# A change to a kernel

A Trainium2 kernel in raw Bass. Each change is traced through the code before it is run; then its result is given, and at the end why.

## The inputs

From the reference program:

~~~python
kernel_name = 'mk_macaron_d1_jaxref_r8_949e32'
~~~

The reference program's inputs, by name, type and shape:

~~~text
L0_attn_x: float32 [1, 2048, 128]
L0_attn_W_attn: float32 [128, 384]
L0_attn_b_attn: float32 [384]
L0_attn_W_proj: float32 [128, 128]
L0_attn_b_proj: float32 [128]
L0_ffn_wqkv: float32 [2, 128, 1536]
L0_ffn_q_scale: float32 [2, 64]
L0_ffn_k_scale: float32 [2, 64]
L0_ffn_wo: float32 [2, 512, 128]
L0_ffn_ln_g: float32 [2, 128]
L0_ffn_ln_b: float32 [2, 128]
L0_ffn_w1: float32 [2, 128, 682]
L0_ffn_b1: float32 [2, 682]
L0_ffn_w2: float32 [2, 341, 128]
L0_ffn_b2: float32 [2, 128]
~~~

## The kernel

This version passes the check below. Parts that the changes do not touch are left out, as marked.

~~~python
from contextlib import ExitStack
import numpy as np
import concourse.bass as bass
from concourse import mybir
F32 = mybir.dt.float32
F32R = mybir.dt.float32r
BF16 = mybir.dt.bfloat16
ALU = mybir.AluOpType
ACT = mybir.ActivationFunctionType
AX_X = mybir.AxisListType.X
P = 128
T = 2048
C = 128
NT = T // P
# ... lines 15 to 23 left out
H2, D2 = 16, 8
SLOT = 32
NG = 4
HG = H2 // NG
NQ = T // 512
MROW = 24
def past(eng, sem, value):
    if isinstance(value, int) and value <= 0:
        return
    eng.wait_ge(sem, value)
# ... lines 34 to 45 left out
def ln_vector(dve, nc, K, S, n):
    for i in range(NT):
        nc.vector.bn_stats(K.st6[:, i, :], K.x[:, i, :]).then_inc(S["ln_stat"], 1)
    dve.wait_ge(S["ln_stat"], 16 * (n + 1))
    for i in range(NT):
        nc.vector.bn_aggr(K.mv[:, i, :], K.st6[:, i, :]).then_inc(S["ln_aggr"], 1)
    dve.wait_ge(S["ln_aggr"], 16 * (n + 1))
    nc.vector.tensor_scalar(K.vare[:, :], K.mv[:, :, 1], LN_EPS, None, ALU.add).then_inc(S["ln_var"], 1)
    dve.wait_ge(S["ln_sd"], n + 1)
    nc.vector.reciprocal(K.rstd[:, :], K.sd[:, :]).then_inc(S["ln_rstd"], 1)
    dve.wait_ge(S["ln_rstd"], n + 1)
    for i in range(NT):
        nc.vector.tensor_scalar(K.y[:, i, :], K.x[:, i, :], K.mv[:, i, 0:1], K.rstd_at(i),
                                ALU.subtract, ALU.mult).then_inc(S["ln_y"], 1)
# ... lines 60 to 64 left out
        def sb(name, shape, dt=F32):
            return stack.enter_context(nc.sbuf_tensor(name, shape, dt))
        self.x = sb("x_tok", [P, NT, C])
        self.y = sb("y_tok", [P, NT, C])
        self.ident = sb("ident", [P, P])
# ... lines 70 to 77 left out
def ffn_block(nc, K, S, dram, which):
    with ExitStack() as stack:
        def sb(name, shape, dt=F32):
            return stack.enter_context(nc.sbuf_tensor(f"{name}_{which}", shape, dt))
# ... lines 82 to 117 left out
        ps = stack.enter_context(nc.psum_tensor(f"ps_{which}", [P, 8, 512], F32))
# ... lines 119 to 121 left out
        kt = qkt[:, 2 * INNER:].rearrange("p (b s t) -> p b s t", s=2, b=INNER // P)
        yT = sS[:, :]
# ... lines 124 to 134 left out
        def _(sp):
# ... lines 136 to 162 left out
            def exchange():
                for out, src in ((st[1:P, 0, 1], st[0:P - 1, 1, 1]), (st[0:1, 0, 1, 1:], st[P - 1:P, 1, 1, :NT - 1]),
                                 (st[0:P - 1, 1, 0], st[1:P, 0, 0]), (st[P - 1:P, 1, 0, :NT - 1], st[0:1, 0, 0, 1:])):
                    sp.dma_start(out, src).then_inc(S["exchanged"], 16)
            if which == 0:
                sp.dma_start(K.x[:, :, :], dram["x"].rearrange("(i p) c -> p i c", p=P)).then_inc(S["x_in"], 16)
                sp.dma_start(K.ident[:, :], dram["ident"]).then_inc(S["consts"], 16)
# ... lines 170 to 175 left out
            for l in range(DEPTH):
# ... lines 177 to 182 left out
                for i, p in tiles(sp):
                    past(sp, S["pv"], 16 * L + i - 1)
                    sp.dma_start(vs[:, p], v[:, i + 1]).then_inc(S["v_stage"][p], 16)
                    own, before = (slice(64, P), slice(0, 64)) if p else (slice(0, 64), slice(64, P))
                    sp.dma_start(ve[own, p], v[0:64, i + 1]).then_inc(S["v_stage"][p], 16)
                    sp.dma_start(ve[before, p], v[64:P, i]).then_inc(S["v_stage"][p], 16)
# ... lines 189 to 198 left out
        def _(pool):
# ... lines 200 to 203 left out
            for l in range(DEPTH):
# ... lines 205 to 207 left out
                for g in groups(pool):
                    pool.wait_ge(S["inv_norm"], 4 * L + g + 1)
                    for j in range(4):
                        i, p = 4 * g + j, j % 2
                        nc.gpsimd.tensor_tensor(
# ... lines 213 to 215 left out
                            ALU.mult).then_inc(S["unit"], 1)
                        pool.wait_ge(S["unit"], 16 * L + i + 1)
# ... lines 218 to 225 left out
        def _(dve):
            dve.wait_ge(S["x_in"], 16)
            dve.wait_ge(S["consts"], 32 + 16 * which)
            if which == 0:
                nc.vector.tensor_copy(K.identb[:, :], K.ident[:, :]).then_inc(S["const_b"], 1)
# ... lines 231 to 234 left out
            for l in range(DEPTH):
                L = DEPTH * which + l
                nc.vector.memset(yT[C // 2:C, 0:1], 0.0).then_inc(S["first_zero"], 1)
                dve.wait_ge(S["w_qkv"], 48 * (L + 1))
                for g in groups(dve):
                    for j in range(4):
                        i, p = 4 * g + j, j % 2
                        dve.wait_ge(S["squares"], 16 * L + i + 1)
                        nc.vector.tensor_reduce(ss[:, i], sq[:, p].rearrange("p (h d) -> p h d", d=DH),
                                                AX_X, ALU.add).then_inc(S["sumsq"], 1)
# ... lines 245 to 250 left out
                    four = slice(4 * g, 4 * g + 4) if isinstance(g, int) else bass.ds(4 * g, 4)
# ... lines 252 to 258 left out
                    nc.vector.tensor_scalar(ss[:, four], nrm4[:, :, :], 1.0, None, ALU.mult).then_inc(S["inv_norm"], 1)
                def rotate(i, p):
# ... lines 261 to 272 left out
                    nc.vector.tensor_tensor(qk2[:, p], ta[:, p], tb[:, :], ALU.add).then_inc(S["rot"], 1)
# ... lines 274 to 294 left out
                def add_attn(i):
                    dve.wait_ge(S["wo_mm"], 16 * L + i + 1)
                    nc.vector.tensor_tensor(K.y[:, i], K.y[:, i], ps[:, 0, 0:C], ALU.add).then_inc(S["y_attn"], 1)
# ... lines 298 to 313 left out
                if l == 0:
                    dve.wait_ge(S["st_set"], 2 * (which + 1))
                    nc.vector.bn_stats(st[0:1, 0, 1, 0, :], zrow[:, 0:C // 2]).then_inc(S["st_first"], 1)
# ... lines 317 to 330 left out
                nc.vector.tensor_scalar(vareh[:, :, :], mvh[:, :, :, 1], LN_EPS, None, ALU.add).then_inc(S["h_var"], 1)
# ... lines 332 to 342 left out
                def add_mlp(g):
                    dve.wait_ge(S["w2_mm"], 4 * L + g + 1)
                    yg = K.y[:, 4 * g:4 * g + 4].rearrange("p i c -> p (i c)")
                    nc.vector.tensor_tensor(yg, yg, ps[:, 4 + g % 2, :], ALU.add).then_inc(S["y_mlp"], 1)
# ... lines 347 to 352 left out
                for g in range(NT // 4):
# ... lines 354 to 356 left out
                    for c, (_, hc) in enumerate(CH):
                        u = NC_ * g + c
                        dve.wait_ge(S["gelu"], 12 * L + u + 1)
                        nc.vector.scalar_tensor_tensor(
                            out=hid[0:hc, g % 2, c, :], in0=ps[0:hc, 2 * (u % 2), :], scalar=b1[0:hc, c:c + 1],
                            in1=gel[0:hc, u % 2, :], op0=ALU.add, op1=ALU.mult).then_inc(S["gate"], 1)
# ... lines 363 to 366 left out
            nc.vector.scalar_tensor_tensor(
                out=K.x[:, :, :].rearrange("p i c -> p (i c)"), in0=K.y[:, :, :].rearrange("p i c -> p (i c)"),
                scalar=0.5, in1=K.x[:, :, :].rearrange("p i c -> p (i c)"),
                op0=ALU.mult, op1=ALU.add).then_inc(S["x_ffn"], 1)
        @block.scalar
        def _(act):
            ln_scalar(act, nc, K, S, 2 * which)
            for l in range(DEPTH):
                L = DEPTH * which + l
                def out_y(g):
                    n = 512 if g + 1 < NT // 4 else 511
                    act.wait_ge(S["tp"], 4 * L + g + 1)
                    nc.scalar.copy(yT[0:64, 512 * g:512 * g + 512], ps[0:64, 6 + g % 2, :]).then_inc(S["ht"], 1)
                    nc.scalar.copy(yT[64:P, 512 * g + 1:512 * g + 1 + n], ps[64:P, 6 + g % 2, 0:n]).then_inc(S["ht"], 1)
                def out_qkv(g):
# ... lines 382 to 389 left out
                    four = slice(4 * g, 4 * g + 4) if isinstance(g, int) else bass.ds(4 * g, 4)
                    act.wait_ge(S["sumsq"], 16 * L + 4 * g + 4)
                    nc.scalar.activation(nrm[:, four], ss[:, four], ACT.Sqrt).then_inc(S["norms"], 1)
# ... lines 393 to 400 left out
                def out_turned(i, p, z):
                    act.wait_ge(S["tq" if z == 0 else "tk"], 16 * L + i + 1)
                    past(act, S["scores"], 16 * L + i)
                    nc.scalar.copy(kt[:, :, p, :] if z else qt[:, p], ps[:, z].rearrange("p (c t) -> p c t", t=P)
                                   ).then_inc(S["qt" if z == 0 else "kt"], 1)
                def out_pt(i, p):
                    act.wait_ge(S["ptr"], 16 * L + i + 1)
                    past(act, S["pv"], 16 * L + i)
                    nc.scalar.copy(pt[:, :, :], ps[:, 4:6].rearrange("p b (h t) -> p (b h) t", t=P)).then_inc(S["pt"], 1)
                def out_ot(i):
                    act.wait_ge(S["otr"], 16 * L + i + 1)
                    past(act, S["wo_mm"], 16 * L + i)
                    nc.scalar.copy(oT[:, :, :], ps[:, 0].rearrange("p (b t) -> p b t", t=P)).then_inc(S["ot"], 1)
                def exps(i, p):
                    act.wait_ge(S["less_max"], 16 * L + i + 1)
                    nc.scalar.activation(prob[:, p], prob[:, p], ACT.Exp).then_inc(S["exps"], 1)
# ... lines 417 to 459 left out
        def _(pe):
            pe.wait_ge(S["const_b"], 2 + which)
            for l in range(DEPTH):
                L = DEPTH * which + l
                def turn(L, g):
                    if L % DEPTH == 0:
                        pe.wait_ge(S["ln_y"], 32 * which + 4 * (g + 1))
                    else:
                        pe.wait_ge(S["y_mlp"], 4 * (L - 1) + g + 1)
                        pe.wait_ge(S["hT"], 8 * L)
                    past(pe, S["ht"], 8 * L + 2 * (g - 1))
                    for j in range(4):
                        mm = nc.tensor.transpose(ps[:, 6 + g % 2, j * P:(j + 1) * P], K.y[:, 4 * g + j], K.ident[:, :])
                    mm.then_inc(S["tp"], 1)
                def project(i):
                    p = i % 2
                    pe.wait_ge(S["ht"], 8 * L + 2 * (i // 4 + 1))
                    past(pe, S["qk_out"], 16 * L + i - 1)
                    past(pe, S["squares"], 16 * L + i - 1)
                    past(pe, S["v_out"], 16 * L + i - 1)
                    for z in range(3):
                        bank = 2 * p + z if z < 2 else 4 + p
                        mm = nc.tensor.matmul(ps[:, bank, :], yT[:, P * i:P * (i + 1)],
                                              wqkv[:, INNER * z:INNER * (z + 1)], start=True, stop=True)
                    mm.then_inc(S["qkv"], 1)
# ... lines 485 to 496 left out
                def turn_k(i, p):
                    pe.wait_ge(S["rot"], 16 * L + i + 1)
                    past(pe, S["kt"], 16 * L + i)
                    for b in range(4):
                        mm = nc.tensor.transpose(ps[:, 1, b * P:(b + 1) * P],
                                                 qk2[:, p, (4 + b) * P:(5 + b) * P], K.ident[:, :])
                    mm.then_inc(S["tk"], 1)
                def turn_q(i, p):
                    past(pe, S["qt"], 16 * L + i)
                    past(pe, S["y_attn"], 16 * L + i - 2)
                    for b in range(4):
                        mm = nc.tensor.transpose(ps[:, 0, b * P:(b + 1) * P], qk2[:, p, b * P:(b + 1) * P],
                                                 K.ident[:, :])
                    mm.then_inc(S["tq"], 1)
                def score(i, p):
# ... lines 512 to 515 left out
                    for b in range(2):
                        nc.tensor.matmul(
                            ps[:, 2 + b].rearrange("p (h k) -> p h k", k=P), K.identb[:, :],
                            mask[:, variant].rearrange("p (o k) -> p o k", o=1).broadcast_to((P, 4, P)),
# ... lines 520 to 530 left out
                def turn_p(i, p):
                    pe.wait_ge(S["exps"], 16 * L + i + 1)
                    past(pe, S["pt"], 16 * L + i)
                    for h in range(HEADS):
                        mm = nc.tensor.transpose(ps[:, 4 + h // 4, (h % 4) * P:(h % 4 + 1) * P],
                                                 prob[:, p, h, :], K.ident[:, :])
                    mm.then_inc(S["ptr"], 1)
                def weigh(i, p, heads, v_staged):
                    if heads[0] == 0:
                        pe.wait_ge(S["pt"], 16 * L + i + 1)
                        pe.wait_ge(S["v_stage"][p], v_staged)
                        past(pe, S["o_norm"], 16 * L + i)
                    for h in heads:
                        out = o_bank(ps)[:, h // 4, h % 4, :]
                        s = 4 * (h % 2) + h // 2
                        nc.tensor.matmul(out[0:64], pt[:, s, 0:64], ve[:, p, h, :], start=True, stop=True)
                        mm = nc.tensor.matmul(out[64:P], pt[:, s, 64:P], vs[:, p, h, :], start=True, stop=True)
                    if heads[-1] == HEADS - 1:
                        mm.then_inc(S["pv"], 1)
                def turn_o(i, q_out):
                    pe.wait_ge(S["o_norm"], 16 * L + i + 1)
                    pe.wait_ge(S["qt"], q_out)
                    for b in range(4):
                        mm = nc.tensor.transpose(ps[:, 0, b * P:(b + 1) * P], ot[:, b * P:(b + 1) * P], K.ident[:, :])
                    mm.then_inc(S["otr"], 1)
                def output(i):
                    pe.wait_ge(S["ot"], 16 * L + i + 1)
                    for b in range(4):
                        mm = nc.tensor.matmul(ps[:, 0, 0:C], oT[:, b, :], wo[:, b, :], start=(b == 0), stop=(b == 3))
                    mm.then_inc(S["wo_mm"], 1)
                def step(i, p, v_staged):
# ... lines 562 to 572 left out
                    if not static or 1 <= i <= NT:
                        weigh(i - 1, 1 - p, range(0, 4), v_staged)
                    if not static or i + 1 < NT:
                        turn_q(i + 1, 1 - p)
                    if not static or 1 <= i <= NT:
                        weigh(i - 1, 1 - p, range(4, HEADS), v_staged)
# ... lines 579 to 588 left out
                def turn_h(g):
                    past(pe, S["hT"], 8 * L + 2 * (g - 1))
                    for i in range(4 * g, 4 * g + 4):
                        pe.wait_ge(S["h_norm"], 32 * L + 2 * i + 2)
                        nc.tensor.transpose(ps[:, 6 + g % 2, (i % 4) * P:(i % 4 + 1) * P], hn[:, i % 4, :],
                                            K.ident[:, :]).then_inc(S["h_tp"], 1)
                def down(g):
                    pe.wait_ge(S["gate"], 12 * L + NC_ * (g + 1))
                    past(pe, S["y_mlp"], 4 * L + g - 1)
                    for j in range(4):
                        for c, (_, hc) in enumerate(CH):
# ... lines 600 to 608 left out
                nc.tensor.transpose(ps[:, 5, 0:1], zn[:, :], K.ident[0:1, 0:1]).then_inc(S["h_first_tp"], 1)
                for g in range(NT // 4):
# ... lines 611 to 614 left out
                    for c, (h0, hc) in enumerate(CH):
# ... lines 616 to 624 left out
                if l + 1 < DEPTH:
                    turn(L + 1, 0)
                    turn(L + 1, 1)
                down(NT // 4 - 1)
CHUNKS = (0, 2, 3, 1)
WORK = [(c, g) for c in CHUNKS for g in range(NG)]
def key_steps(n):
    return 4 * (WORK[n][0] + 1)
# ... lines 633 to 645 stand in the diff
            return stack.enter_context(nc.sbuf_tensor(f"c_{name}", shape, dt))
        qs = sb("qs", [P, NT, H2, SLOT])
        ks = sb("ks", [P, NT, H2, SLOT])
        vv = sb("vv", [P, NT, H2, SLOT])
        kT = sb("kT", [P, NG, T], F32R)
        qmT = sb("qmT", [P, 2, HG, 512], F32R)
        qT = sb("qT", [P, 2, HG, 512], F32R)
        own = sb("own", [P, HG])
        pr = sb("pr", [P, 2, HG, 512])
        watt = sb("watt", [P, 3 * C])
        batt = sb("batt", [P, 3 * C])
        wproj = sb("wproj", [P, C])
        bproj = sb("bproj", [P, C])
        r2c = sb("r2c", [P, NT, D2 // 2])
        r2s = sb("r2s", [P, NT, 2, D2 // 2])
        cmf = sb("cmf", [P, 2, P])
# ... lines 662 to 672 stand in the diff
        neghi = sb("neghi", [P, 4 * HG], F32R)
        rsum = sb("rsum", [P, 4, HG])
# ... lines 675 to 680 stand in the diff
        @block.sync
        def _(sp):
            sp.dma_start(watt[:, :], dram["W_attn"]).then_inc(S["c_in"], 16)
            sp.dma_start(wproj[:, :], dram["W_proj"]).then_inc(S["c_in"], 16)
            sp.dma_start(batt[:, :], dram["b_attn"].partition_broadcast(P)).then_inc(S["c_in"], 16)
            sp.dma_start(bproj[:, :], dram["b_proj"].partition_broadcast(P)).then_inc(S["c_in"], 16)
            sp.dma_start(cmf[:, :, :], dram["causal_mask"]).then_inc(S["c_in"], 16)
            sp.dma_start(own[:, :], dram["own"]).then_inc(S["c_in"], 16)
            sp.dma_start(r2c[:, :, :], dram["rope2_c"]).then_inc(S["c_in"], 16)
            sp.dma_start(r2s[:, :, :, :], dram["rope2_s"]).then_inc(S["c_in"], 16)
        @block.gpsimd
        def _(pool):
            nc.gpsimd.memset(qs[:, :, :, MROW:], 0.0).then_inc(S["c_zero"], 1)
            nc.gpsimd.memset(ks[:, :, :, MROW:MROW + 2], 1.0).then_inc(S["c_zero"], 1)
            nc.gpsimd.memset(ks[:, :, :, MROW + 2:], 0.0).then_inc(S["c_zero"], 1)
            nc.gpsimd.memset(vv[:, :, :, D2:D2 + 1], 1.0).then_inc(S["c_zero"], 1)
            nc.gpsimd.memset(vv[:, :, :, D2 + 1:], 0.0).then_inc(S["c_zero"], 1)
            pool.wait_ge(S["c_in"], 16 * 8)
            pool.wait_ge(S["ln_y"], 32)
            for g in range(NT // 4):
                pool.wait_ge(S["c_sin"], 2 * (g + 1))
                qk = raw[:, g % 2, :, 0:2 * C].rearrange("p i (m d) -> p i m d", d=4)
                nc.gpsimd.tensor_tensor(
                    qk, qk, r2c[:, 4 * g:4 * g + 4].rearrange("p i (o d) -> p i o d", o=1).broadcast_to((P, 4, 64, 4)),
                    ALU.mult).then_inc(S["c_cos"], 1)
            nc.gpsimd.tensor_tensor(
                K.x[:, :, :], K.x[:, :, :],
                bproj[:, :].rearrange("p (o c) -> p o c", o=1).broadcast_to((P, NT, C)), ALU.add).then_inc(S["c_xb"], 1)
# ... lines 709 to 725 stand in the diff
                for a in range(2):
                    halves = raw[:, g % 2, :, 0:2 * C].rearrange("p i (h a d) -> p i h a d", a=2, d=4)
                    nc.vector.tensor_tensor(
                        cb[:, :, :].rearrange("p i (h a d) -> p i h a d", a=2, d=4)[:, :, :, a],
                        halves[:, :, :, 1 - a],
                        r2s[:, 4 * g:4 * g + 4, a].rearrange("p i (o d) -> p i o d", o=1).broadcast_to((P, 4, 32, 4)),
                        ALU.mult).then_inc(S["c_sin"], 1)
            def parts(g):
                dve.wait_ge(S["c_cos"], g + 1)
                qk = raw[:, g % 2, :, 0:2 * C]
# ... lines 736 to 742 stand in the diff
                    nc.vector.tensor_tensor(out, slots(qk[:, :, z * C:(z + 1) * C]),
                                            slots(hi[:, :, z * C:(z + 1) * C].bitcast(F32)),
                                            ALU.subtract).then_inc(S["c_lo"], 1)
            for g in range(NT // 4):
                biased(g)
                if g >= 1:
# ... lines 749 to 751 left out
            def finish_max(n):
                c, g = WORK[n]
                dve.wait_ge(S["c_max"], MAX_BASE[n + 1])
                past(dve, S["c_neg"], n)
                nc.vector.tensor_reduce(m16[:, :], mparts[:, n % 2, :, 0:c + 1], AX_X, ALU.max).then_inc(S["c_mfin"], 1)
                dve.wait_ge(S["c_mfin"], n + 1)
                past(dve, S["c_mlo"], n)
                nc.vector.tensor_scalar(neg[:, :], m16[:, :], -1.0, None, ALU.mult).then_inc(S["c_neg"], 1)
                dve.wait_ge(S["c_neg"], n + 1)
                nc.vector.tensor_copy(neghi[:, :], neg[:, :]).then_inc(S["c_neghi"], 1)
                dve.wait_ge(S["c_neghi"], n + 1)
                dve.wait_ge(S["c_qm_tp"], n + 1)
                high = neghi[:, :].bitcast(F32).rearrange("p (j h) -> p j h", h=HG)
                nc.vector.tensor_copy(qs[:, 4 * c:4 * c + 4, HG * g:HG * (g + 1), MROW], high).then_inc(S["c_mrow"], 1)
                nc.vector.tensor_tensor(qs[:, 4 * c:4 * c + 4, HG * g:HG * (g + 1), MROW + 1],
                                        neg[:, :].rearrange("p (j h) -> p j h", h=HG), high,
                                        ALU.subtract).then_inc(S["c_mlo"], 1)
            def take_out(n):
                dve.wait_ge(S["c_pv"], KEY_BASE[n + 1])
                past(dve, S["c_acc_tp"], n)
                nc.vector.tensor_copy(acc[:, :], ps[:, ACC, :]).then_inc(S["c_acc"], 1)
            def finish_out(n):
                c, g = WORK[n]
                dve.wait_ge(S["c_acc_tp"], n + 1)
                past(dve, S["c_o"], n)
                by_head = ps[:, MISC].rearrange("p (j h d) -> p j h d", j=4, d=SLOT)
                nc.vector.reciprocal(rsum[:, :, :], by_head[:, :, :, D2]).then_inc(S["c_rsum"], 1)
                dve.wait_ge(S["c_rsum"], n + 1)
                nc.vector.tensor_tensor(
                    o[:, 4 * c:4 * c + 4, 32 * g:32 * (g + 1)].rearrange("p j (h d) -> p j h d", d=D2),
# ... lines 782 to 808 stand in the diff
            for b in range(4):
                dve.wait_ge(S["c_proj"], b + 1)
                xb = K.x[:, 4 * b:4 * b + 4].rearrange("p i c -> p (i c)")
                nc.vector.tensor_tensor(xb, xb, ps[:, 2 + b % 2, :], ALU.add).then_inc(S["x_attn"], 1)
# ... lines 813 to 842 stand in the diff
                    nc.scalar.activation(out[:, n % 2, h], ps[:, MISC], ACT.Identity,
                                         scale=own[:, h:h + 1]).then_inc(done, 1)
            def spread_qm(n, heads):
                past(act, S["c_mx"], MAX_BASE[n - 1] if n else 0)
                spread(n, heads, qmT, S["c_qm_tp"], S["c_qm"])
            def spread_q(n, heads):
                past(act, S["c_st"], 2 * KEY_BASE[n - 1] if n else 0)
                spread(n, heads, qT, S["c_q_tp"], S["c_q"])
            def exps(n, kt, pair):
                c = WORK[n][0]
                step = KEY_BASE[n] + kt
                off = P * max(0, kt - 4 * c)
                unit = 2 * step + pair
                act.wait_ge(S["c_st"], unit + 1)
                past(act, S["c_pv"], step - 1)
# ... lines 858 to 921 stand in the diff
                out = ps[:, MX + unit % 2, :]
                mm = nc.tensor.matmul(out[:, 0:width], qmT[:, n % 2, h, P * j:P * (j + 1)],
                                      kT[:, g, 512 * part:512 * part + width], start=True, stop=True)
                if last:
                    mm = nc.tensor.matmul(out[:, width - P:width], K.identb[:, :], cmask[:, 0, :],
                                          start=False, stop=True, skip_group_check=True)
                mm.then_inc(S["c_mx"], 1)
            def score_pair(n, kt, pair):
                c, g = WORK[n]
                unit = 2 * (KEY_BASE[n] + kt) + pair
                off = P * max(0, kt - 4 * c)
                past(pe, S["c_exp"], unit - 1)
                for a in range(2):
                    out = ps[:, 2 * (unit % 2) + a, :]
                    mm = nc.tensor.matmul(out[:, off:], kT[:, g, P * kt:P * (kt + 1)], qT[:, n % 2, 2 * pair + a, off:],
                                          start=True, stop=True)
                    if kt >= 4 * c:
                        mm = nc.tensor.matmul(out[:, off:off + P], K.identb[:, :], cmask[:, 1, :],
                                              start=False, stop=True, skip_group_check=True)
                mm.then_inc(S["c_st"], 1)
            def weigh(n, kt):
                c, g = WORK[n]
                step = KEY_BASE[n] + kt
                off = P * max(0, kt - 4 * c)
                pe.wait_ge(S["c_exp"], 2 * step + 2)
                if kt == 0:
                    past(pe, S["c_acc"], n)
                for h in range(HG):
                    mm = nc.tensor.matmul(ps[SLOT * h:SLOT * (h + 1), ACC, off:], vv[:, kt, HG * g + h, :],
                                          pr[:, step % 2, h, off:], start=(kt == 0), stop=(kt >= 4 * c),
# ... lines 952 to 1003 stand in the diff
                past(pe, S["c_ot"], b - 1)
                for j in range(4):
                    mm = nc.tensor.transpose(ps[:, b % 2, P * j:P * (j + 1)], o[:, 4 * b + j, :], K.ident[:, :])
                mm.then_inc(S["c_ot_tp"], 1)
                pe.wait_ge(S["c_ot"], b + 1)
                past(pe, S["x_attn"], b - 1)
# ... lines 1010 to 1013 left out
def build(nc, dram):
    with ExitStack() as stack:
        K = Keep(nc, stack)
        S = {name: stack.enter_context(nc.semaphore(name)) for name in SEMS.split()}
        S["v_stage"] = [stack.enter_context(nc.semaphore(f"v_stage{p}")) for p in range(2)]
        ffn_block(nc, K, S, dram, 0)
        causal_block(nc, K, S, dram)
        ffn_block(nc, K, S, dram, 1)
SEMS = """first_zero x_in consts rope_in const_b x_attn x_ffn stored
ln_stat ln_aggr ln_var ln_sd ln_rstd ln_y
w_qkv w_o w_mlp exchanged v_ones st_set st_first
# ... lines 1025 to 1032 stand in the diff
    t = np.arange(T, dtype=f)
    half = np.arange(0, DH, 2, dtype=f)
    inv = (f(1.0) / np.power(f(10000.0), half / f(DH), dtype=f)).astype(f)
    freq = t[:, None] * inv[None, :]
    base = (half + f(0.4 * DH)) / f(1.4 * DH)
    power = (t - f(T // 2)) / f(WINDOW // 2)
    scale = np.power(base[None, :], power[:, None], dtype=f)
# ... lines 1040 to 1054 left out
    frac = (f(2.0) * np.arange(D2 // 2, dtype=f)) / f(D2)
# ... lines 1056 to 1058 left out
    return {"ident": np.eye(P, dtype=f), "local_mask": local, "rope_c": rope_c, "rope_s": rope_s,
            "own": (r // SLOT == np.arange(HG)[None, :]).astype(f), "rope2_c": by_tile(c2), "rope2_s": by_tile(np.stack([-s2, s2], 1)), "causal_mask": causal}
# ... lines 1061 to 1064 left out
def kernel(**inputs):
# ... lines 1066 to 1070 left out
    given["x"] = given["x"].reshape(T, C)
    for name, a in {**given, **constants()}.items():
        arrays[f"in_{name}"] = a
        dram[name] = nc.dram_tensor(f"in_{name}", a.shape, mybir.dt.from_np(a.dtype), kind="ExternalInput").ap()
    dram["out"] = nc.dram_tensor("out_0", (T, C), F32, kind="ExternalOutput").ap()
    build(nc, dram)
    r = _run(nc, [arrays], core_ids=[0])
    return r.results[0]["out_0"].reshape(1, T, C)
~~~

## The check

Each version is built for the chip and then run in the instruction-level simulator with its race detector on. The run must end, and the outputs must be finite and agree with the reference within bounds. A version can fail by a data race, a semaphore race, a deadlock, NaN or inf, wrong values, a read of memory that it has not written, or a refusal by the build. The simulator fills memory that was never written with NaN and refuses most reads of bytes that still belong to an earlier tile.

## Change 1, to the kernel above

~~~diff
--- before.py
+++ after.py
@@ -633,13 +633,31 @@
 def max_units(n):
     c = WORK[n][0]
     return [(j, h, part) for j in range(4) for h in range(HG) for part in range(c + 1)]
-def max_share(n, k):
-    units, before = max_units(n), key_steps(n - 1)
-    over = before - (3 if before > 4 else 2)
-    lo, hi = min(k, over) * len(units) // over, min(k + 1, over) * len(units) // over
-    return list(enumerate(units))[lo:hi]
 MAX_BASE = [sum(len(max_units(m)) for m in range(n)) for n in range(len(WORK) + 1)]
 KEY_BASE = [sum(key_steps(m) for m in range(n)) for n in range(len(WORK) + 1)]
+KEY_STEPS = [(n, kt) for n in range(len(WORK)) for kt in range(key_steps(n))]
+def lay_out():
+    maxima, bank = [], []
+    done, turned = MAX_BASE[1], 2
+    for s, (n, kt) in enumerate(KEY_STEPS):
+        rate = [-(-(MAX_BASE[m + 1] - done) // max(1, KEY_BASE[m] - 2 - s))
+                for m in range(1, len(WORK)) if MAX_BASE[m + 1] > done]
+        new = min(done + max(rate, default=0), MAX_BASE[turned])
+        job = None
+        if n >= 1 and kt == 1:
+            job = ("acc", n - 1)
+        elif n + 1 < len(WORK) and kt == key_steps(n) - 2:
+            job = ("q", n + 1)
+        elif turned < len(WORK) and done >= MAX_BASE[turned - 1]:
+            job = ("qm", turned)
+            turned += 1
+        maxima.append(range(done, new))
+        bank.append(job)
+        done = new
+    return maxima, bank
+MAX_UNITS = [(n, *unit) for n in range(len(WORK)) for unit in max_units(n)]
+MAX_AT, MISC_AT = lay_out()
+MISC_ORDER = [("qm", 0), ("qm", 1), ("q", 0)] + [job for job in MISC_AT if job] + [("acc", len(WORK) - 1)]
 def causal_block(nc, K, S, dram):
     with ExitStack() as stack:
         def sb(name, shape, dt=F32):
@@ -662,11 +680,11 @@
         cmask = sb("cmask", [P, 2, P], BF16)
         acc = sb("acc", [P, 512])
         spare = pr[:, :, :, :].rearrange("p s h t -> p (s h t)")
-        raw = spare[:, 0:3072].rearrange("p (s i n) -> p s i n", s=2, i=4)
+        raw = spare[:, 0:2048].rearrange("p (s i n) -> p s i n", s=2, i=4)
         cb = spare[:, 3072:4096].rearrange("p (i n) -> p i n", i=4)
-        yT = acc[:, :]
         oT = spare[:, 0:1024].rearrange("p (s n) -> p s n", s=2)
         hi = kT[:, NG - 1, T - 1024:T].rearrange("p (i n) -> p i n", i=4)
+        yT2 = sb("yT2", [P, 512])
         mparts = sb("mparts", [P, 2, 4 * HG, NQ])
         m16 = sb("m16", [P, 4 * HG])
         neg = sb("neg", [P, 4 * HG])
@@ -675,6 +693,7 @@
         o = K.y[:, :, :]
         ps = stack.enter_context(nc.psum_tensor("c_ps", [P, 8, 512], F32))
         MX, ACC, MISC = 4, 6, 7
+        yT = (acc[:, :], yT2[:, :])
         def slots(ap):
             return ap.rearrange("p i (h d) -> p i h d", d=D2)
         block = stack.enter_context(nc.Block())
@@ -709,17 +728,21 @@
         @block.vector
         def _(dve):
             dve.wait_ge(S["x_ffn"], 1)
+            ln_vector(dve, nc, K, S, 1)
             dve.wait_ge(S["c_in"], 16 * 8)
             nc.vector.tensor_copy(cmask[:, :, :], cmf[:, :, :]).then_inc(S["c_bias"], 1)
-            ln_vector(dve, nc, K, S, 1)
             def biased(g):
                 dve.wait_ge(S["c_qkv"], g + 1)
                 past(dve, S["c_lo"], 2 * (g - 1))
-                past(dve, S["c_v"], g - 1)
+                b = 3 * (g % 2)
                 nc.vector.tensor_tensor(
-                    raw[:, g % 2], ps[:, 0:4, 0:3 * C],
-                    batt[:, :].rearrange("p (o n) -> p o n", o=1).broadcast_to((P, 4, 3 * C)),
+                    raw[:, g % 2], ps[:, b:b + 2].rearrange("p b (i n) -> p (b i) n", n=2 * C),
+                    batt[:, 0:2 * C].rearrange("p (o n) -> p o n", o=1).broadcast_to((P, 4, 2 * C)),
                     ALU.add).then_inc(S["c_biased"], 1)
+                bv = batt[:, 2 * C:].rearrange("p (o h d) -> p o h d", o=1, d=D2)
+                nc.vector.tensor_tensor(
+                    vv[:, 4 * g:4 * g + 4, :, 0:D2], slots(ps[:, b + 2].rearrange("p (i n) -> p i n", n=C)),
+                    bv.broadcast_to((P, 4, H2, D2)), ALU.add).then_inc(S["c_v"], 1)
             def sine(g):
                 dve.wait_ge(S["c_biased"], g + 1)
                 past(dve, S["c_rot"], g)
@@ -736,7 +759,7 @@
                 dve.wait_ge(S["c_sin"], 2 * (g + 1))
                 nc.vector.tensor_tensor(qk, qk, cb[:, :, :], ALU.add).then_inc(S["c_rot"], 1)
                 dve.wait_ge(S["c_rot"], g + 1)
-                past(dve, S["c_ks"], g)
+                past(dve, S["c_qs"], 2 * g)
                 nc.vector.tensor_copy(hi[:, :, :], qk).then_inc(S["c_hi"], 1)
                 dve.wait_ge(S["c_hi"], g + 1)
                 for z, out in ((0, qs[:, 4 * g:4 * g + 4, :, 16:24]), (1, ks[:, 4 * g:4 * g + 4, :, 8:16])):
@@ -782,27 +805,24 @@
                     by_head[:, :, :, 0:D2],
                     rsum[:, :, :].rearrange("p j (h o) -> p j h o", o=1).broadcast_to((P, 4, HG, D2)),
                     ALU.mult).then_inc(S["c_o"], 1)
-            def unit_max(n, u, j, h, part):
-                unit = MAX_BASE[n] + u
+            def unit_max(unit):
+                n, j, h, part = MAX_UNITS[unit]
                 width = 512 if part < WORK[n][0] else P * (j + 1)
                 dve.wait_ge(S["c_mx"], unit + 1)
                 past(dve, S["c_mfin"], n - 1)
                 nc.vector.tensor_reduce(mparts[:, n % 2, HG * j + h, part:part + 1],
                                         ps[:, MX + unit % 2, 0:width], AX_X, ALU.max).then_inc(S["c_max"], 1)
-            for u, (j, h, part) in enumerate(max_units(0)):
-                unit_max(0, u, j, h, part)
-            finish_max(0)
-            for n in range(1, len(WORK) + 1):
-                for kt in range(key_steps(n - 1)):
-                    if n < len(WORK):
-                        for u, (j, h, part) in max_share(n, kt):
-                            unit_max(n, u, j, h, part)
-                    if n >= 2 and kt == 0:
-                        take_out(n - 2)
-                    if n >= 2 and kt == 1:
-                        finish_out(n - 2)
-                if n < len(WORK):
+                if unit + 1 == MAX_BASE[n + 1]:
                     finish_max(n)
+            for unit in range(MAX_BASE[1]):
+                unit_max(unit)
+            for s, (n, kt) in enumerate(KEY_STEPS):
+                for unit in MAX_AT[s]:
+                    unit_max(unit)
+                if n >= 1 and kt == 0:
+                    take_out(n - 1)
+                if n >= 1 and kt == 1:
+                    finish_out(n - 1)
             take_out(len(WORK) - 1)
             finish_out(len(WORK) - 1)
             dve.wait_ge(S["c_xb"], 1)
@@ -813,30 +833,35 @@
         @block.scalar
         def _(act):
             ln_scalar(act, nc, K, S, 1)
-            act.wait_ge(S["c_zero"], 5)
-            def out_y(g):
-                act.wait_ge(S["c_tp"], g + 1)
-                past(act, S["c_qkv"], g)
-                nc.scalar.copy(yT, ps[:, 4 + g % 2, :]).then_inc(S["c_ht"], 1)
-            out_y(0)
-            for g in range(NT // 4):
-                if g + 1 < NT // 4:
-                    out_y(g + 1)
+            def out_turned(t):
+                act.wait_ge(S["c_tp"], t + 1)
+                if t < 4:
+                    past(act, S["c_qkv"], t - 1)
+                    out = yT[t % 2]
+                else:
+                    out = kT[:, t % 4, 512 * (t // 4 - 1):512 * (t // 4)]
+                nc.scalar.copy(out, ps[:, 6 + t % 2]).then_inc(S["c_turned"], 1)
+            def high_parts(g):
                 four = slice(4 * g, 4 * g + 4)
-                act.wait_ge(S["c_biased"], g + 1)
-                nc.scalar.copy(vv[:, four, :, 0:D2], slots(raw[:, g % 2, :, 2 * C:])).then_inc(S["c_v"], 1)
                 act.wait_ge(S["c_hi"], g + 1)
                 high = hi[:, :, :].bitcast(F32)
                 for a in range(2):
+                    nc.scalar.copy(ks[:, four, :, 2 * D2 * a:2 * D2 * a + D2], slots(high[:, :, C:])
+                                   ).then_inc(S["c_ks"], 1)
+                for a in range(2):
                     nc.scalar.copy(qs[:, four, :, D2 * a:D2 * (a + 1)], slots(high[:, :, 0:C])).then_inc(S["c_qs"], 1)
-                    done = nc.scalar.copy(ks[:, four, :, 2 * D2 * a:2 * D2 * a + D2], slots(high[:, :, C:]))
-                    if a:
-                        done.then_inc(S["c_ks"], 1)
-                    else:
-                        done.then_inc(S["c_qs"], 1)
-            for u in range(4 * NG):
-                act.wait_ge(S["c_kt_tp"], u + 1)
-                nc.scalar.copy(kT[:, u // 4, 512 * (u % 4):512 * (u % 4) + 512], ps[:, u % 4, :]).then_inc(S["c_kt"], 1)
+            out_turned(0)
+            out_turned(1)
+            act.wait_ge(S["c_zero"], 5)
+            for g in range(NT // 4):
+                if g + 2 < 4:
+                    out_turned(g + 2)
+                high_parts(g)
+                if g >= 1:
+                    for t in range(4 * g, 4 * g + 4):
+                        out_turned(t)
+            for t in range(16, 20):
+                out_turned(t)
             def spread(n, heads, out, turned, done):
                 act.wait_ge(turned, n + 1)
                 for h in heads:
@@ -858,64 +883,89 @@
                 nc.scalar.activation(pr[:, step % 2, 2 * pair:2 * pair + 2, off:],
                                      ps[:, 2 * (unit % 2):2 * (unit % 2) + 2, off:], ACT.Exp,
                                      scale=float(D2) ** -0.5).then_inc(S["c_exp"], 1)
+            def spread_job(s, heads):
+                if MISC_AT[s] and MISC_AT[s][0] == "qm":
+                    spread_qm(MISC_AT[s][1], heads)
+                if MISC_AT[s] and MISC_AT[s][0] == "q":
+                    spread_q(MISC_AT[s][1], heads)
             spread_qm(0, range(HG))
             spread_qm(1, range(HG))
             spread_q(0, range(HG))
-            for n in range(1, len(WORK) + 1):
-                last, mid = key_steps(n - 1) - 1, key_steps(n - 1) // 2
-                for kt in range(last + 1):
-                    exps(n - 1, kt, 0)
-                    if n + 1 < len(WORK) and kt == mid + 1:
-                        spread_qm(n + 1, (2, 3))
-                    if n < len(WORK) and kt == last:
-                        spread_q(n, (0, 1))
-                    exps(n - 1, kt, 1)
-                    if n + 1 < len(WORK) and kt == mid:
-                        spread_qm(n + 1, (0, 1))
-                    if n < len(WORK) and kt == last:
-                        spread_q(n, (2, 3))
+            for s, (n, kt) in enumerate(KEY_STEPS):
+                exps(n, kt, 0)
+                spread_job(s, (0, 1))
+                exps(n, kt, 1)
+                spread_job(s, (2, 3))
             for b in range(4):
                 act.wait_ge(S["c_ot_tp"], b + 1)
                 past(act, S["c_proj"], b - 1)
                 nc.scalar.copy(oT[:, b % 2], ps[:, b % 2]).then_inc(S["c_ot"], 1)
         @block.tensor
         def _(pe):
-            def turn(g):
-                pe.wait_ge(S["ln_y"], 16 + 4 * (g + 1))
-                past(pe, S["c_ht"], g - 1)
+            def group(ap, t, g):
+                return ap[:, t, HG * g:HG * (g + 1)].rearrange("p h s -> p (h s)")
+            def turn_next(t):
+                past(pe, S["c_turned"], t - 1)
+                if t < 4:
+                    pe.wait_ge(S["ln_y"], 16 + 4 * (t + 1))
+                else:
+                    pe.wait_ge(S["c_ks"], 2 * (t // 4))
+                    pe.wait_ge(S["c_lo"], 8 if t == 15 else 2 * (t // 4))
+                    pe.wait_ge(S["c_zero"], 5)
                 for j in range(4):
-                    mm = nc.tensor.transpose(ps[:, 4 + g % 2, P * j:P * (j + 1)], K.y[:, 4 * g + j], K.ident[:, :])
+                    src = K.y[:, 4 * t + j] if t < 4 else group(ks, 4 * (t // 4 - 1) + j, t % 4)
+                    mm = nc.tensor.transpose(ps[:, 6 + t % 2, P * j:P * (j + 1)], src, K.ident[:, :])
                 mm.then_inc(S["c_tp"], 1)
-            turn(0)
+            def project(g):
+                pe.wait_ge(S["c_turned"], g + 1)
+                past(pe, S["c_v"], g - 1)
+                for j in range(4):
+                    yj = yT[g % 2][:, P * j:P * (j + 1)]
+                    nc.tensor.matmul(ps[:, 3 * (g % 2) + j // 2, 2 * C * (j % 2):2 * C * (j % 2 + 1)], yj,
+                                     watt[:, 0:2 * C], start=True, stop=True)
+                    mm = nc.tensor.matmul(ps[:, 3 * (g % 2) + 2, C * j:C * (j + 1)], yj, watt[:, 2 * C:],
+                                          start=True, stop=True)
+                mm.then_inc(S["c_qkv"], 1)
+            turn_next(0)
+            turn_next(1)
             pe.wait_ge(S["c_in"], 16 * 8)
             for g in range(NT // 4):
-                if g + 1 < NT // 4:
-                    turn(g + 1)
-                pe.wait_ge(S["c_ht"], g + 1)
-                past(pe, S["c_biased"], g)
-                for j in range(4):
-                    mm = nc.tensor.matmul(ps[:, j, 0:3 * C], yT[:, P * j:P * (j + 1)], watt[:, :], start=True, stop=True)
-                mm.then_inc(S["c_qkv"], 1)
-            def group(ap, t, g):
-                return ap[:, t, HG * g:HG * (g + 1)].rearrange("p h s -> p (h s)")
-            pe.wait_ge(S["c_ks"], NT // 4)
-            pe.wait_ge(S["c_qs"], 3 * NT // 4)
-            pe.wait_ge(S["c_lo"], NT // 2)
+                project(g)
+                if g + 2 < 4:
+                    turn_next(g + 2)
+                if g >= 2:
+                    for t in range(4 * (g - 1), 4 * g):
+                        turn_next(t)
+            for t in range(12, 20):
+                turn_next(t)
+            pe.wait_ge(S["c_qs"], 2 * NT // 4)
             pe.wait_ge(S["c_bias"], 1)
-            for u in range(4 * NG):
-                past(pe, S["c_kt"], u - 3)
-                for j in range(4):
-                    mm = nc.tensor.transpose(ps[:, u % 4, P * j:P * (j + 1)], group(ks, 4 * (u % 4) + j, u // 4),
-                                             K.ident[:, :])
-                mm.then_inc(S["c_kt_tp"], 1)
-            def turn_queries(n, done):
+            pe.wait_ge(S["c_v"], NT // 4)
+            pe.wait_ge(S["c_turned"], 20)
+            def misc_free(kind, n):
+                k = MISC_ORDER.index((kind, n))
+                if k:
+                    before, m = MISC_ORDER[k - 1]
+                    if before == "acc":
+                        pe.wait_ge(S["c_o"], m + 1)
+                    elif before == "q":
+                        pe.wait_ge(S["c_q"], HG * (m + 1))
+                    else:
+                        pe.wait_ge(S["c_qm"], HG * (m + 1))
+            def turn_queries(kind, n):
                 c, g = WORK[n]
+                misc_free(kind, n)
+                if kind == "q":
+                    pe.wait_ge(S["c_mrow"], n + 1)
+                    pe.wait_ge(S["c_mlo"], n + 1)
                 for j in range(4):
                     mm = nc.tensor.transpose(ps[:, MISC, P * j:P * (j + 1)], group(qs, 4 * c + j, g), K.ident[:, :])
-                mm.then_inc(done, 1)
-            def max_unit(n, u, j, h, part):
+                mm.then_inc(S["c_q_tp" if kind == "q" else "c_qm_tp"], 1)
+            def max_unit(unit):
+                n, j, h, part = MAX_UNITS[unit]
                 c, g = WORK[n]
-                unit = MAX_BASE[n] + u
+                if unit == MAX_BASE[n]:
+                    pe.wait_ge(S["c_qm"], HG * (n + 1))
                 last = part == c
                 width = P * (j + 1) if last else 512
                 past(pe, S["c_max"], unit - 1)
@@ -952,52 +1002,37 @@
                                           skip_group_check=True)
                 mm.then_inc(S["c_pv"], 1)
             def turn_acc(n):
+                misc_free("acc", n)
                 pe.wait_ge(S["c_acc"], n + 1)
                 for j in range(4):
                     mm = nc.tensor.transpose(ps[:, MISC, P * j:P * (j + 1)], acc[:, P * j:P * (j + 1)], K.ident[:, :])
                 mm.then_inc(S["c_acc_tp"], 1)
-            turn_queries(0, S["c_qm_tp"])
-            pe.wait_ge(S["c_qm"], HG)
-            turn_queries(1, S["c_qm_tp"])
-            for u, (j, h, part) in enumerate(max_units(0)):
-                max_unit(0, u, j, h, part)
-            pe.wait_ge(S["c_mrow"], 1)
-            pe.wait_ge(S["c_mlo"], 1)
-            pe.wait_ge(S["c_qm"], 2 * HG)
-            turn_queries(0, S["c_q_tp"])
-            for n in range(1, len(WORK) + 1):
-                last, mid = key_steps(n - 1) - 1, key_steps(n - 1) // 2
-                pe.wait_ge(S["c_q"], HG * n)
-                if n < len(WORK):
-                    pe.wait_ge(S["c_qm"], HG * (n + 1))
-                for kt in range(last + 1):
-                    share = max_share(n, kt) if n < len(WORK) else []
-                    lots = [share[len(share) * q // 4:len(share) * (q + 1) // 4] for q in range(4)]
-                    def max_lot(q):
-                        for u, (j, h, part) in lots[q]:
-                            max_unit(n, u, j, h, part)
-                    max_lot(0)
-                    score_pair(n - 1, kt, 0)
-                    if n >= 2 and kt == 1:
-                        turn_acc(n - 2)
-                    max_lot(1)
-                    if n + 1 < len(WORK) and kt == mid:
-                        past(pe, S["c_o"], n - 1)
-                        turn_queries(n + 1, S["c_qm_tp"])
-                    if n < len(WORK) and kt == last:
-                        pe.wait_ge(S["c_mrow"], n + 1)
-                        pe.wait_ge(S["c_mlo"], n + 1)
-                        pe.wait_ge(S["c_qm"], HG * min(n + 2, len(WORK)))
-                        past(pe, S["c_o"], n - 1)
-                        turn_queries(n, S["c_q_tp"])
-                    score_pair(n - 1, kt, 1)
-                    max_lot(2)
-                    if kt >= 1:
-                        weigh(n - 1, kt - 1)
-                    elif n >= 2:
-                        weigh(n - 2, key_steps(n - 2) - 1)
-                    max_lot(3)
-            weigh(len(WORK) - 1, key_steps(len(WORK) - 1) - 1)
+            turn_queries("qm", 0)
+            turn_queries("qm", 1)
+            for unit in range(MAX_BASE[1]):
+                max_unit(unit)
+            turn_queries("q", 0)
+            for s, (n, kt) in enumerate(KEY_STEPS):
+                lots = [MAX_AT[s][len(MAX_AT[s]) * q // 4:len(MAX_AT[s]) * (q + 1) // 4] for q in range(4)]
+                for unit in lots[0]:
+                    max_unit(unit)
+                if kt == 0:
+                    pe.wait_ge(S["c_q"], HG * (n + 1))
+                score_pair(n, kt, 0)
+                if MISC_AT[s] and MISC_AT[s][0] == "acc":
+                    turn_acc(MISC_AT[s][1])
+                elif MISC_AT[s]:
+                    turn_queries(*MISC_AT[s])
+                for unit in lots[1]:
+                    max_unit(unit)
+                score_pair(n, kt, 1)
+                for unit in lots[2]:
+                    max_unit(unit)
+                if s >= 1:
+                    weigh(*KEY_STEPS[s - 1])
+                for unit in lots[3]:
+                    max_unit(unit)
+            weigh(*KEY_STEPS[-1])
             turn_acc(len(WORK) - 1)
             pe.wait_ge(S["c_o"], len(WORK))
             for b in range(4):
@@ -1025,8 +1060,8 @@
 tp ht qkv squares v_out sumsq qk_out norms norm_max norm_over inv_norm
 unit cos_part sin_part rot tq tk qt kt scores row_max less_max exps ptr pt pv row_sum o_norm otr ot wo_mm y_attn
 hid_ones h_first h_first_tp hT_first h_stat h_aggr h_var h_sd h_rstd h_norm h_tp hT w1_mm gelu gate w2_mm y_mlp
-c_in c_zero c_bias c_ys c_tp c_ht c_qkv c_biased c_cos c_sin c_rot c_hi c_qs c_ks c_lo c_v
-c_kt_tp c_kt c_qm_tp c_qm c_mx c_max c_mfin c_neg c_neghi c_mrow c_mlo c_q_tp c_q
+c_in c_zero c_bias c_tp c_turned c_qkv c_biased c_cos c_sin c_rot c_hi c_qs c_ks c_lo c_v
+c_qm_tp c_qm c_mx c_max c_mfin c_neg c_neghi c_mrow c_mlo c_q_tp c_q
 c_st c_exp c_pv c_acc c_acc_tp c_rsum c_o c_ot_tp c_ot c_proj c_xb"""
 def constants():
     f = np.float32
~~~

### Trace

1. Hunks in order.
 - `max_share` gives way to `lay_out`, with `KEY_STEPS`, `MAX_AT`, `MISC_AT`, `MISC_ORDER`.
 - `raw` shrinks to `spare[:, 0:2048]`; `yT` becomes `(acc, yT2)`, where `yT2` is a new 2 KiB SBUF tensor.
 - DVE: `ln_vector` comes before the `c_in` wait; `biased` reads banks `b..b+2` and writes `vv` itself; `parts` waits `c_qs`; `unit_max` calls `finish_max`.
 - ACT: `out_turned` and `high_parts` replace `out_y` and the `kT` loop; `spread_job` follows `MISC_AT`.
 - PE: `turn_next` (banks 6, 7), `project` (banks 0–5), `misc_free` for bank 7, and the step loop.
 - Names: `c_turned` arrives; `c_ht`, `c_kt`, `c_kt_tp` and `c_ys` go.

2. Space. qs, ks, vv take 3×32768 = 98304; kT 32768; qmT, qT, pr 3×16384 = 49152; sum 180224. watt and batt 3072, wproj and bproj 1024, r2c 256, r2s 512, cmf 1024, cmask 512, acc 2048, mparts 512 make 189184. The five small ones (own, m16, neg, neghi, rsum) add 272: 189456. Keep's x, y and ident add 16896: 206352. yT2 adds 2048: 208400. The Trainium skill's SBUF page leaves about 208 KiB, so about 4,400 remain. Part of Keep is left out; what its uses show (st6 384, mv 128, three 64-byte vectors, identb 256) is about 960. It fits on the printed lines.

3. Projection shapes. Tile j writes q,k to bank `3*(g%2)+j//2`, columns 256*(j%2), and v to bank `+2`, columns 128*j. Does the second `start=True` in a bank spoil the first? The skill's PSUM page says it clears bits, not data, and nothing accumulates here. `biased` reads `(b i)` with steps 512 = 2×256, so four rows of 256 line up with j = 0..3. The v operand is [P,4,16,8] on all three sides. One PSUM input per DVE instruction is legal.

4. Reuse of banks 0–5. `project(2)` waits `c_v` ≥ 1, incremented by the second of `biased(0)`'s reads on the in-order DVE queue, so both reads are over. `project(3)` waits 2. Before the main phase `c_v` ≥ 4 frees 0–5 and `c_turned` ≥ 20 frees 6 and 7.

5. `yT`. `out_turned(2)` overwrites `acc` after `c_qkv` ≥ 1, that is `project(0)`; `out_turned(3)` needs 2. `project(g)` waits `c_turned` ≥ g+1. Banks 6/7: `turn_next(t)` waits `c_turned` ≥ t-1, the copy of t-2. Closed.

6. `hi` lives in `kT[:, 3, 1024:2048]`. Which new copies land there? t%4 = 3 and t//4-1 ≥ 2: t = 15 (1024:1536) and t = 19 (1536:2048). ACT's reads of `hi` end in `high_parts(3)`, ahead of `out_turned(12..15)`; `turn_next(15)` waits `c_turned` ≥ 14, which comes after those reads, and `c_tp` 16 carries that back to ACT. DVE's last reads are `c_lo` 7 and 8; `turn_next(15)` waits 8 and `c_tp` 16 carries that to ACT. The overwrite by `parts(g)` waits `c_qs` ≥ 2g; ACT issues the ks copies before the qs ones, so both are covered.

7. Sources of the key transposes. t = 4 reads tiles 0–3: `c_ks` ≥ 2 (two per g), `c_lo` ≥ 2 (two per g, qs and ks), `c_zero` 5. t = 16 reads tiles 12–15 with `c_ks` 8 and `c_lo` 8. `c_qs` ≥ 8 agrees with two per g. The new `vv` write by DVE has no `c_zero` wait, but the memsets cover columns 8 onward and this one 0:8. PE has both `c_zero` 5 and `c_v` 4 before `weigh`.

8. Can the prologue lock? `high_parts(0)` needs `parts(0)`; even if the left-out loop lines run that after `biased(1)`, `project(1)` needs only `c_turned` 2. `turn_next(6)` needs `out_turned(4)`, behind `high_parts(1)`, hence possibly `biased(2)`; `project(2)` precedes turn 4 and needs `c_turned` 3. `turn_next(10)` needs `out_turned(8)`, behind `high_parts(2)`, hence `biased(3)`; `project(3)` precedes turn 8. `turn_next(14)` needs `high_parts(3)`, all of whose inputs are then issued. No cycle.

9. The schedule. MAX_BASE is 0,16,32,48,64,112,160,208,256,320,… ; KEY_BASE 0,4,8,12,16,28,40,…. By hand, (s: done→new, job):
 - 0: 16→24 qm2; 1: 24→32 none; 2: 32→39 q1; 3: 39→46 qm3.
 - 4: 46→53 none (46<48); 5: 53→60 acc0; 6: 60→64, capped, q2; 7: stays 64, qm4.
 - 8: 64→72 qm5; 9: 80 acc1; 10: 88 q3; 11: 96; 12: 104; 13: 112 acc2; 14: 117 q4; 15: 122 qm6.
 Does a `q n` job wait on maxima that PE has not issued? q1 needs 32 after s=1: met. q2 needs 48 by s=5: 60. q3 needs 64 by s=9: 80. q4 needs 112 by s=13: exactly 112. Later blocks have 8 to 16 steps, with two taken by acc and q, and 3 to 5 units a step; q5 needs 160 by step 25 and has it. The cap stands one whole work item ahead of the qm condition, so it does not bind there. The last items need 32 units per 8 steps. All qm, q and acc jobs find places.

10. qmT and qT slots. qm n is placed when done ≥ MAX_BASE[n-1], so `spread_qm`'s `c_mx` wait is on issued matmuls. The cap keeps item n's units to a later step, and its first unit waits `c_qm` ≥ 4(n+1). `spread_q` waits `c_st` ≥ 2·KEY_BASE[n-1]; `score_pair` at kt 0 waits `c_q`.

11. Bank 7. Each job waits for the reader of the job before it: `c_o`, `c_q` or `c_qm`. The earlier job stands in an earlier step, so ACT reaches it: `exps(s,0)`, spread, `exps(s,1)`, spread, with both score pairs of s issued in that PE step. acc n-1 at kt 1 waits `c_acc`; `take_out` at kt 0 waits `c_pv`, incremented by `weigh` in that same PE step. At s=13 `finish_max(4)` comes ahead of `finish_out(2)` and needs `c_qm_tp` 5, issued at s=7.

12. MROW. `finish_max(n)` waits `c_qm_tp` n+1 before writing `qs`, and q n waits `c_mrow` and `c_mlo` n+1. Bank 4/5 units keep `c_max` ≥ unit-1. `pr` over `raw` and `cb`: PE has `c_lo` 8 before the first scores, so `exps` follows all their readers.

13. Forecast: no fault found. The riskiest access is the t = 15 copy into `kT` over `hi`, closed by `8 if t == 15`; next is the tight q4 at step 14, which the count meets. The left-out Keep lines and DVE loop lines keep some doubt.

Verdict before the run: it passes the check (chance of passing: 86 in 100).

### Result

The version passed the check.

## Why change 1 passed

A near version failed with a data race:

~~~text
RaceCondition: Single-core race (core 0)
WRITE(c_kT) without proper synchronization with prior op READ(c_kT) which is Activation instruction #301, but this WRITE is only synchronized with Activation instructions through #298.
Prior Instruction I-5961 : ACT TensorCopy out=[dt.float32@c_qs_set+8:[[8192, 128], [32, 64], [1, 8]]] in=[dt.float32@c_kT_set+7168:[[8192, 128], [256, 4], [1, 128]]]  update:S[c_qs]++1
Current Instruction I-3698 : DVE TensorCopy wait:S[c_ks]>=1 out=[dt.float32r@c_kT_set+7168:[[8192, 128], [1, 1024]]] in=[dt.float32@c_pr_set+1024:[[4096, 128], [1, 1024]]]  update:S[c_hi]++1
~~~

From that version to this one:

~~~diff
--- before.py
+++ after.py
@@ -760,5 +760,5 @@
                 nc.vector.tensor_tensor(qk, qk, cb[:, :, :], ALU.add).then_inc(S["c_rot"], 1)
                 dve.wait_ge(S["c_rot"], g + 1)
-                past(dve, S["c_ks"], g)
+                past(dve, S["c_qs"], 2 * g)
                 nc.vector.tensor_copy(hi[:, :, :], qk).then_inc(S["c_hi"], 1)
                 dve.wait_ge(S["c_hi"], g + 1)
~~~

The narrowest place is `hi`, the region `kT[:, NG - 1, T - 1024:T]` that DVE rewrites once per group while ACT copies from it. The rule is in the code: a counter protects a buffer only if the count awaited covers its last read.

Before the change, ACT's copies alternated qs and ks. `c_ks` rose once per group, on the last of the four copies, so `past(dve, S["c_ks"], g)` covered all four. `high_parts` now issues both ks copies first, each incrementing `c_ks`, then both qs copies, each incrementing `c_qs`.

The near version kept the old wait. Its message shows the group 1 write: the source at `c_pr_set+1024` is the second half of `raw`, and the wait is `S[c_ks]>=1`. The first ks copy meets that, so DVE is ordered only through Activation #298. The unfinished read is #301, the copy to `c_qs_set+8` with `S[c_qs]++1`, which is the second qs copy.

`past(dve, S["c_qs"], 2 * g)` waits for the last copy of every earlier group. ACT's strict FIFO, as the Trainium skill's PSUM page states it, puts the ks copies before that. The later copies of t = 15 and 19 into the same bytes follow `c_lo` 8.

On a chip. No chip run of this version is shown, and a pass in the simulator leaves that open.

The trace in hindsight. The forecast was right. Step 6 decided it: it tests the overwrite by `parts(g)`, counts `c_qs` ≥ 2g and notes that the ks copies come first, which is what the near version lacked. Step 13 calls the t = 15 copy the riskiest, though the near run broke at the overwrite step 6 had closed.



Step 2 rested partly on left-out lines of Keep, and step 8 on left-out loop lines of DVE; the pass settles that the space suffices and the prologue does not lock in the simulator. Step 9 ran s = 0 to 15 by hand, and those numbers recount correctly; that every later job finds a step was an estimate, which the pass also settles.

To carry over. When copies that share a source buffer are reordered or their increments moved between semaphores, recheck every wait that guards the buffer's next overwrite: the awaited count must cover the last read in the new order.
